# A change to a kernel

A Trainium2 kernel in raw Bass. Each change is traced through the code before it is run; then its result is given, and at the end why.

## The inputs

From the reference program:

~~~python
kernel_name = 'mk_dlrm_tower_d1_rec_r8_851d7a'
~~~

The reference program's inputs, by name, type and shape:

~~~text
dense_ctx: float32 [2048, 16]
ids: int32 [2048, 40]
tbl_0: float32 [1000, 64]
tbl_1: float32 [12500, 64]
tbl_2: float32 [1250, 64]
tbl_3: float32 [1250, 64]
tbl_4: float32 [125000, 64]
tbl_5: float32 [12500, 64]
tbl_6: float32 [12500, 64]
tbl_7: float32 [1000, 64]
tbl_8: float32 [125000, 64]
tbl_9: float32 [12500, 64]
tbl_10: float32 [1000, 64]
tbl_11: float32 [1000, 64]
tbl_12: float32 [1000, 64]
tbl_13: float32 [125000, 64]
tbl_14: float32 [1000, 64]
tbl_15: float32 [1250, 64]
tbl_16: float32 [1250, 64]
tbl_17: float32 [12500, 64]
tbl_18: float32 [1000, 64]
tbl_19: float32 [1250, 64]
tbl_20: float32 [1000, 64]
tbl_21: float32 [1000, 64]
tbl_22: float32 [1250, 64]
tbl_23: float32 [12500, 64]
tbl_24: float32 [1250, 64]
tbl_25: float32 [12500, 64]
tbl_26: float32 [12500, 64]
tbl_27: float32 [1000, 64]
tbl_28: float32 [1250, 64]
tbl_29: float32 [1000, 64]
tbl_30: float32 [1000, 64]
tbl_31: float32 [1000, 64]
tbl_32: float32 [1000, 64]
tbl_33: float32 [1000, 64]
tbl_34: float32 [1000, 64]
tbl_35: float32 [1000, 64]
tbl_36: float32 [1000, 64]
tbl_37: float32 [1000, 64]
tbl_38: float32 [1000, 64]
tbl_39: float32 [1000, 64]
W_top1: float32 [796, 512]
b_top1: float32 [512]
W_top2: float32 [512, 256]
b_top2: float32 [256]
W_top3: float32 [256, 1]
L0_rec_param: float32 [64, 780, 64]
~~~

## The kernel

This version passes the check below.

~~~python
from contextlib import ExitStack
from itertools import product
import concourse.bass as bass
import numpy as np
from concourse import mybir
F32 = mybir.dt.float32
I32 = mybir.dt.int32
ALU = mybir.AluOpType
ACT = mybir.ActivationFunctionType
AX = mybir.AxisListType
P = 128
FIELDS = 40
E = 64
B = 2048
CH = 512
NCH = B // CH
BT = CH // P
DENSE = 16
H1, H2 = 512, 256
DUOS = FIELDS // 2
FIELD_AT = list(range(34, 40)) + list(range(34))
HOT = [0, 1, 2]
WARMING = 5
ACT_ONES = [3, 5, 9, 11, 15]
VOCAB = 1000
PIECES = 8
PIECE = VOCAB // PIECES
MOST = PIECE // 16 * 16
ROWS = 8
ROW_DUOS = [[0, 1, 2, 3], [4, 5, 6, 7]]
KEPT = ROW_DUOS[0] + ROW_DUOS[1]
HALVES = len(ROW_DUOS)
SIDE = ROWS // 2
BATCH = 4
NB = FIELDS * FIELDS // 32
NU = BATCH * NB
class Chunk:
    def __init__(self, second, dve_sums, order, pool_sums=()):
        self.samples = [(m, 0) for m in range(SIDE, DUOS)] + [(m, 1) for m in range(second, DUOS)]
        self.samples.sort()
        self.field_units = []
        for m in range(DUOS):
            done = [d for x, h in self.samples if x == m for d in ROW_DUOS[h]]
            self.field_units += [("full", m, k) for k in range(m) if k not in done]
            if m % 2:
                self.field_units.append(("diag", m - 1, m))
        self.nf = len(self.field_units) // BATCH
        self.ns = len(self.samples)
        self.dve_sums = dve_sums
        self.pool_sums = list(pool_sums)
        self.act_sums = [i for i in range(self.ns) if i not in dve_sums and i not in pool_sums]
        self.batches = []
        for n, x in enumerate(order):
            self.batches.append(("fields" if x == "f" else "samples", order[:n].count(x)))
        self.at = {x: n for n, x in enumerate(self.batches)}
        assert self.batches[-1] == ("fields", self.nf - 1) and order.count("s") == self.ns and len(order) == NB
        self.first = {}
        self.last = {}
        for u in range(NU):
            kind, x = self.batches[u // BATCH]
            used = self.field_units[BATCH * x + u % BATCH][1:] if kind == "fields" else self.samples[x][:1]
            for d in used:
                self.last[d] = u
            for d in range(max(used) + 1):
                self.first.setdefault(d, u)
        self.fgroups = -(-self.nf // 8)
        self.sgroups = -(-self.ns // 8)
        self.groups = [(kind, g) for g in range(4) for kind in ("fields", "samples")]
        self.groups = [x for x in self.groups if x[1] < (self.fgroups if x[0] == "fields" else self.sgroups)]
        ends = [("samples", self.sgroups - 1), ("fields", self.fgroups - 1)]
        self.groups = [x for x in self.groups if x not in ends] + ends
        self.group_no = {x: n for n, x in enumerate(self.groups)}
KINDS = [
    Chunk(second=16, dve_sums=[1, 5, 8, 11, 15, 18], order="ffssfffsffsfsfsffsfsffsfsfsffsfsffsfsfsffsfsffsfsf"),
    Chunk(second=14, dve_sums=[2, 5, 7, 9, 11, 14, 16, 19], order="ffsfsffsfsfsfsfsffsfsfsfsfsfsffsfsfsfsfsffsfsfsfsf"),
    Chunk(second=10, dve_sums=[0, 3, 6, 8, 9, 13, 15], order="ffssfffsssfsfsfsfsfssfsfsfsfsfsffsssfsfsfsfssfsfsf", pool_sums=[17, 19, 22, 24]),
]
KIND_OF = [0, 1, 1, 2]
CHUNKS = [KINDS[x] for x in KIND_OF]
FIELDS_BEFORE = [sum(x.nf for x in CHUNKS[:c]) for c in range(NCH)]
QUADS = BATCH // 2
SLOTS = 16
GROUP_BATCHES = SLOTS // QUADS
PER_GROUP = P // (2 * ROWS)
NG = 7
DENSE_ROW = P - DENSE
for _kind in KINDS:
    assert len(_kind.groups) == NG and 2 * ROWS * _kind.ns <= P * _kind.sgroups - DENSE
ZGROUPS_BEFORE = [sum(x.fgroups for x in CHUNKS[:c]) for c in range(NCH + 1)]
SGROUPS_BEFORE = [sum(x.sgroups for x in CHUNKS[:c]) for c in range(NCH)]
ALL_SGROUPS = [(c, g) for c in range(NCH) for g in range(CHUNKS[c].sgroups)]
SUM_PLACES = 2
RING = 3
PROD = 6
DPROD = 5
APROD = 6
POOL_PROD = 4
POOL_LATE = 10
FOLDS = 5
SLACK = 1
LAYER_BATCHES = (9, 14, 19, 24, 29, 35, 41)
RAW = 4
STAGE = 4
ZS = 9
TURN = 10
LEAD = 12
FIRST_LEAD = 4
SUM_AT = {}
for _c in range(NCH):
    for _b, (_kind, _x) in enumerate(CHUNKS[_c].batches):
        if _kind == "fields" and (_c, _x) != (NCH - 1, CHUNKS[_c].nf - 1):
            _next = CHUNKS[_c].batches[(_b + 1) % NB][0]
            SUM_AT[NU * _c + BATCH * _b + (6 if _next == "samples" else 5)] = (_c, _x)
def apart(at):
    return not any(at - 4 <= x <= at for x in SUM_AT)
AUX_AT = {}
DUO_AT = {}
_at = -TURN
for _c in range(NCH):
    _first = CHUNKS[_c].first
    _early = min(_first[_d] - TURN * _d for _d in range(DUOS))
    for _d in range(DUOS):
        _at = max(_at + TURN - 1, NU * _c + TURN * _d + _early - (LEAD if _c else FIRST_LEAD))
        _at = max(0, min(_at, NU * _c + _first[_d]))
        DUO_AT[_c, _d] = _at
        if _at < NU * _c + _first[_d] - 4:
            DUO_AT[_c, _d] = next((_at + u for u in (0, 1, -1, 2, -2, 3) if apart(_at + u)), _at)
        AUX_AT.setdefault(DUO_AT[_c, _d], []).append(("duo", _c, _d))
def clear(at):
    return not any(at - 5 < x < at + 4 for x in AUX_AT)
def place(at, use):
    AUX_AT.setdefault(next((u for u in range(at, at + 12) if clear(u)), at), []).append(use)
BACK_AT = (3, 5, 6)
for _at, _d in zip(BACK_AT, HOT):
    AUX_AT.setdefault(_at, []).append(("back", 0, _d))
LAYERS = [("h1", 0), ("h1", 1), ("h1", 2), ("h1", 3), ("h2", 0), ("h2", 1), ("y", 0)]
for _c in range(NCH - 1):
    for _b, (_x, _n) in zip(LAYER_BATCHES, LAYERS):
        place(NU * (_c + 1) + BATCH * _b, (_x, _c, _n))
REDUCE_AT = {}
ROOM = {"h1": 5, "h2": 3}
_waiting = []
for _n in range(NCH * NU):
    _c, _u = divmod(_n, NU)
    _kind, _x = CHUNKS[_c].batches[_u // BATCH]
    if _kind == "samples" and _x in CHUNKS[_c].dve_sums:
        _waiting.append((_c, _x, _u % BATCH))
    _room = (_n in SUM_AT) + sum(ROOM.get(x[0], 0) for x in AUX_AT.get(_n + 1, ()))
    if _n == NCH * NU - 1 or len(_waiting) == DPROD:
        _room = max(_room, len(_waiting) if _n == NCH * NU - 1 else 1)
    for _ in range(min(_room, len(_waiting))):
        REDUCE_AT.setdefault(_n, []).append(_waiting.pop(0))
ACT_AT = {}
_at = 0
for _c in range(NCH):
    for _i in CHUNKS[_c].act_sums:
        for _t in range(BATCH):
            _at = max(_at + 3, 4 * (NB * _c + CHUNKS[_c].at["samples", _i] + 1) + 2 * _t + SLACK)
            ACT_AT.setdefault(_at // 4, []).append((_c, _i, _t))
_last = {}
for _n, _sums in ACT_AT.items():
    for _c, _i, _t in _sums:
        _last[_c, _i // PER_GROUP] = max(_last.get((_c, _i // PER_GROUP), 0), BATCH * _n + 6)
for _n, _sums in REDUCE_AT.items():
    for _c, _i, _t in _sums:
        _last[_c, _i // PER_GROUP] = max(_last.get((_c, _i // PER_GROUP), 0), _n + 4)
for _i in CHUNKS[-1].pool_sums:
    _x = NCH - 1, _i // PER_GROUP
    _last[_x] = max(_last.get(_x, 0), NU * (NCH - 1) + BATCH * CHUNKS[-1].at["samples", _i] + 3 + POOL_LATE)
for _c, _g in sorted(_last):
    if (_c, _g) != (NCH - 1, CHUNKS[-1].sgroups - 1):
        place(_last[_c, _g], ("turn", _c, _g))
AUX = [x for at in sorted(AUX_AT) for x in AUX_AT[at]]
AUX_NO = {x: n for n, x in enumerate(AUX)}
PLACE = {}
FREED = {}
_until = []
for _c in range(NCH):
    for _d in range(0, DUOS, 2):
        _free = [n for n, last in enumerate(_until) if last + RING + 1 < DUO_AT[_c, _d]]
        _n = _free[0] if _free else len(_until)
        FREED[_c, _d] = _until[_n] if _free else None
        _until[_n : _n + 1] = [NU * _c + max(CHUNKS[_c].last[_d], CHUNKS[_c].last[_d + 1])]
        PLACE[_c, _d], PLACE[_c, _d + 1] = 2 * _n, 2 * _n + 1
PLACES = 2 * len(_until)
GATHERS = [(_c, _d) for _c in range(NCH) for _d in range(DUOS) if _c or _d not in HOT]
STAGED = [x for x in GATHERS if x[1] not in KEPT]
def pair_index(r, c):
    return r * (2 * FIELDS - 1 - r) // 2 + c - r - 1
def fm_mlp_kernel(nc, dense_t, ids_t, hot_ids, tables, param_b, W1g, b1t, W2t, b2t, W3t, out):
    out_v = out.rearrange("(a n) o -> a (n o)", n=CH)
    with ExitStack() as ctx:
        def sb(name, shape, dt=F32):
            return ctx.enter_context(nc.sbuf_tensor(name, shape, dt))
        def sem(name):
            return ctx.enter_context(nc.semaphore(name))
        ident = sb("ident", [P, P])
        sel = sb("sel", [P, 62])
        idx = sb("idx", [P, NCH, FIELDS, BT], I32)
        kept = sb("kept", [P, 2, HALVES, BT, SIDE * P])
        stage = sb("stage", [P, STAGE, BT, P])
        emb = sb("emb", [P, PLACES, CH])
        raw = sb("raw", [P, RAW, BATCH * P])
        prod = sb("prod", [P, PROD, 2, CH])
        act_prod = sb("act_prod", [P, APROD, 2, CH])
        dve_prod = sb("dve_prod", [P, DPROD, 2, CH])
        sums = sb("sums", [P, BT, SUM_PLACES * P])
        z = sb("z", [P, ZS, CH])
        W1 = sb("W1", [P, NG, H1])
        W2 = sb("W2", [P, H1 // P, H2])
        W3 = sb("W3", [P, H2 // P])
        b1 = sb("b1", [P, H1 // P])
        b2 = sb("b2", [P, H2 // P])
        h1 = sb("h1", [P, H1 // P, CH])
        h2 = sb("h2", [P, H2 // P, CH])
        y_out = h1[0:1, 0, :]
        codes = sb("codes", [P, PIECES])
        less = sb("less", [P, PIECES])
        ring = ctx.enter_context(nc.psum_tensor("ring", [P, RING, 2, CH], F32))
        z_ps = ctx.enter_context(nc.psum_tensor("z_ps", [P, CH], F32))
        aux = ctx.enter_context(nc.psum_tensor("aux", [P, CH], F32))
        first_idx_loaded = sem("first_idx_loaded")
        idx_loaded = sem("idx_loaded")
        ids_loaded = sem("ids_loaded")
        ids_cast = sem("ids_cast")
        ids_zero = sem("ids_zero")
        rows_made = sem("rows_made")
        ids_spread = sem("ids_spread")
        hot_loaded = [sem(f"hot_loaded{i}") for i in range(len(HOT))]
        codes_made = sem("codes_made")
        codes_negated = sem("codes_negated")
        dve_ones = sem("dve_ones")
        act_ones = sem("act_ones")
        act_offs = sem("act_offs")
        act_ids_copied = sem("act_ids_copied")
        hot_used = sem("hot_used")
        consts_loaded = sem("consts_loaded")
        next_W1_loaded = sem("next_W1_loaded")
        consts_made = sem("consts_made")
        ident_zero = sem("ident_zero")
        sel_zero = sem("sel_zero")
        sums_zero = sem("sums_zero")
        pool_waited = sem("pool_waited")
        kept_gathered = [[sem(f"kept_gathered{i}_{j}") for j in range(len(KEPT))] for i in range(2)]
        stage_gathered = [sem(f"stage_gathered{i}") for i in range(STAGE)]
        raw_loaded = [sem(f"raw_loaded{i}") for i in range(RAW)]
        unit_ready = sem("unit_ready")
        prod_done = sem("prod_done")
        act_reduced = sem("act_reduced")
        dve_reduced = sem("dve_reduced")
        pool_folded = sem("pool_folded")
        pool_reduced = sem("pool_reduced")
        group_summed = sem("group_summed")
        z_saved = sem("z_saved")
        dense_loaded = sem("dense_loaded")
        aux_ready = sem("aux_ready")
        aux_saved = sem("aux_saved")
        tail_ready = sem("tail_ready")
        tail_saved = sem("tail_saved")
        stored = sem("stored")
        def staged(c, d):
            if d in KEPT:
                half, at = divmod(KEPT.index(d), SIDE)
                return kept[:, c % 2, half, :, P * at : P * at + P], kept_gathered[c % 2][KEPT.index(d)], (
                    c // 2 - (d in HOT and c % 2 == 0)
                )
            n = STAGED.index((c, d))
            return stage[:, n % STAGE, :, :], stage_gathered[n % STAGE], n // STAGE
        def hot_table(j, side):
            at = j * 2 * CH + side * PIECES * E
            return act_prod.rearrange("p a b n -> p (a b n)")[0:PIECE, at : at + PIECES * E]
        def hot_side(side):
            return slice(E * side, E * side + len(HOT))
        hot_ids_i = h1.bitcast(I32)[:, 2, :]
        hot_ids_f = h1[:, 3, :]
        hot_rows = h1[:, 0, :].rearrange("p (j n) -> p j n", n=P)
        def act_ids(j):
            return dve_prod[0:PIECE, j, 1, :]
        def act_tmp(n):
            return dve_prod[0:PIECE, n % 2, 0, :]
        def spread_id(j, side):
            return ring[:, j, side, :]
        def one_hot(side, k):
            return (kept[0:PIECE, 1, k // BT, k % BT, :], z[0:PIECE, k, :])[side]
        def z_place(c, kind, g):
            return (NG * c + CHUNKS[c].group_no[kind, g]) % ZS
        def z_tenant(c, kind, g):
            return (NG * c + CHUNKS[c].group_no[kind, g] - ZS) // NG
        def sampled(c, i, t):
            if i in CHUNKS[c].pool_sums:
                return BT * CHUNKS[c].pool_sums.index(i) + t
            if i in CHUNKS[c].dve_sums:
                return BT * (sum(len(x.dve_sums) for x in CHUNKS[:c]) + CHUNKS[c].dve_sums.index(i)) + t
            return BT * (sum(len(x.act_sums) for x in CHUNKS[:c]) + CHUNKS[c].act_sums.index(i)) + t
        def dve_group_end(c, g):
            mine = sum(1 for i in CHUNKS[c].dve_sums if i < PER_GROUP * (g + 1))
            return BT * (sum(len(x.dve_sums) for x in CHUNKS[:c]) + mine)
        def act_group_end(c, g):
            mine = sum(1 for i in CHUNKS[c].act_sums if i < PER_GROUP * (g + 1))
            return BT * (sum(len(x.act_sums) for x in CHUNKS[:c]) + mine)
        def pool_group_end(c, g):
            return BT * sum(1 for i in CHUNKS[c].pool_sums if i < PER_GROUP * (g + 1))
        def pool_prod(n):
            half, t = divmod(n % POOL_PROD, 2)
            return kept[:, NCH % 2, half, 2 * t : 2 * t + 2, :]
        def field_prod(c, j, t):
            return prod[:, (BATCH * (FIELDS_BEFORE[c] + j) + t) % PROD, :, :]
        def sums_place(c, g):
            return P * ((SGROUPS_BEFORE[c] + g) % SUM_PLACES)
        def sums_of(c, i):
            at = sums_place(c, i // PER_GROUP) + 2 * ROWS * (i % PER_GROUP)
            return slice(at, at + 2 * ROWS)
        def sums_tenant(c, i):
            n = SGROUPS_BEFORE[c] + i // PER_GROUP - SUM_PLACES
            return ALL_SGROUPS[n] if n >= 0 else None
        def h1_bank(m):
            return ring[:, (NCH * NU - RING + m // 2) % RING, m % 2, :]
        def h2_bank(m):
            return ring[:, (NCH * NU - 1) % RING, m, :]
        block = ctx.enter_context(nc.Block())
        @block.sync
        def _(sp):
            def load_weights(n):
                if n >= RAW:
                    sp.wait_ge(unit_ready, BATCH * (n - RAW + 1))
                sp.dma_start(raw[:, n % RAW, :], param_b[NB * KIND_OF[n // NB] + n % NB]).then_inc(raw_loaded[n % RAW], 16)
            def load_dense(c):
                tenant = z_tenant(c, "samples", CHUNKS[c].sgroups - 1)
                if tenant >= 0:
                    sp.wait_ge(aux_ready, AUX_NO["h1", tenant, H1 // P - 1] + 1)
                else:
                    sp.wait_ge(aux_ready, AUX_NO["duo", 0, HOT[-1]] + 1)
                sp.dma_start(
                    z[DENSE_ROW:, z_place(c, "samples", CHUNKS[c].sgroups - 1), :], dense_t[:, CH * c : CH * c + CH]
                ).then_inc(dense_loaded, 16)
            sp.dma_start(idx[:, 0, :, :], ids_t[:, 0, :, :]).then_inc(first_idx_loaded, 16)
            for side in range(2):
                sp.dma_start(hot_ids_i[hot_side(side)], hot_ids[side]).then_inc(ids_loaded, 16)
            for j, d in enumerate(HOT):
                for side in range(2):
                    whole = tables[2 * d + side].rearrange("(p k) e -> p (k e)", k=PIECES)
                    for at, to in ((0, MOST), (MOST, PIECE)):
                        sp.dma_start(hot_table(j, side)[at:to], whole[at:to]).then_inc(hot_loaded[j], 16)
            for n in range(RAW):
                load_weights(n)
            sp.dma_start(idx[:, 1:, :, :], ids_t[:, 1:, :, :]).then_inc(idx_loaded, 16)
            for n in range(RAW, 3 * RAW):
                load_weights(n)
            sp.dma_start(b1[:], b1t).then_inc(consts_loaded, 16)
            sp.dma_start(b2[:], b2t).then_inc(consts_loaded, 16)
            sp.dma_start(W3[:], W3t).then_inc(consts_loaded, 16)
            sp.dma_start(W1[:], W1g[0]).then_inc(consts_loaded, 16)
            sp.dma_start(W2[:], W2t).then_inc(consts_loaded, 16)
            for n in range(3 * RAW, NCH * NB):
                load_weights(n)
                if n % NB == LAYER_BATCHES[-1]:
                    load_dense(n // NB)
                c = n // NB - 1
                if n % NB == LAYER_BATCHES[-1] and c >= 0 and KIND_OF[c] != KIND_OF[c + 1]:
                    sp.wait_ge(aux_ready, AUX_NO["h1", c, H1 // P - 1] + 1)
                    sp.dma_start(W1[:], W1g[KIND_OF[c + 1]]).then_inc(next_W1_loaded, 16)
        @block.gpsimd
        def _(pool):
            pool.memset(ident[:], 0.0).then_inc(ident_zero, 1)
            pool.wait_ge(ident_zero, 1)
            pool.affine_select(
                out=ident[:], in_=ident[:], compare_op=ALU.not_equal, fill=1.0, base=0, pattern=[[-1, P]],
                channel_multiplier=1,
            ).then_inc(consts_made, 1)
            pool.iota(
                codes[:], pattern=[[1, PIECES]], base=0, channel_multiplier=PIECES, allow_small_or_imprecise_dtypes=True
            ).then_inc(codes_made, 1)
            pool.wait_ge(first_idx_loaded, 16)
            pool.sem_inc(pool_waited, 1)
            for n, (c, d) in enumerate(GATHERS):
                to, landed, times = staged(c, d)
                if n == DUOS - len(HOT):
                    pool.wait_ge(idx_loaded, 16)
                    pool.wait_ge(aux_ready, AUX_NO["duo", 0, HOT[-1]] + 1)
                if d in KEPT:
                    if c >= 2:
                        pool.wait_ge(prod_done, NU * (c - 2) + BATCH * (CHUNKS[c - 2].at["samples", CHUNKS[c - 2].ns - 1] + 1))
                elif STAGED.index((c, d)) >= STAGE:
                    tenant = STAGED[STAGED.index((c, d)) - STAGE]
                    pool.wait_ge(aux_ready, AUX_NO["duo", tenant[0], tenant[1]] + 1)
                for i, (f, t) in enumerate(product((2 * d, 2 * d + 1), range(BT))):
                    if n and i == (0 if c else 1):
                        _, landed_last, times_last = staged(*GATHERS[n - 1])
                        pool.wait_ge(landed_last, 16 * 2 * BT * (times_last + 1))
                        pool.sem_inc(pool_waited, 1)
                    pool.indirect_dma_start(
                        to[:, t, E * (f % 2) : E * (f % 2) + E], None, tables[f],
                        bass.IndirectOffsetOnAxis(ap=idx[:, c, f, t : t + 1], axis=0),
                    ).then_inc(landed, 16)
            for n, (i, t) in enumerate(product(CHUNKS[NCH - 1].pool_sums, range(BT))):
                c = NCH - 1
                pool.wait_ge(aux_ready, AUX_NO["turn", sums_tenant(c, i)[0], sums_tenant(c, i)[1]] + 1)
                pool.wait_ge(prod_done, NU * c + BATCH * CHUNKS[c].at["samples", i] + t + 1)
                part = pool_prod(n).rearrange("p a (j e) -> p (a j) e", e=E)
                half = E // 2
                for fold in range(FOLDS):
                    pool.tensor_tensor(
                        part[:, :, :half], part[:, :, :half], part[:, :, half : 2 * half], ALU.add
                    ).then_inc(pool_folded, 1)
                    pool.wait_ge(pool_folded, FOLDS * n + fold + 1)
                    half //= 2
                pool.tensor_tensor(sums[:, t, sums_of(c, i)], part[:, :, 0], part[:, :, 1], ALU.add).then_inc(
                    pool_reduced, 1
                )
        @block.scalar
        def _(act):
            def save_aux(kind, c, n):
                act.wait_ge(aux_ready, AUX_NO[kind, c, n] + 1)
                if kind == "duo":
                    if n % 2 == 0 and FREED[c, n] is not None:
                        act.wait_ge(prod_done, FREED[c, n] + 1)
                    act.activation(emb[:, PLACE[c, n], :], aux[:], ACT.Copy).then_inc(aux_saved, 1)
                elif kind == "back":
                    act.activation(staged(c, n)[0], aux.rearrange("p (t n) -> p t n", n=P), ACT.Copy).then_inc(aux_saved, 1)
                elif kind == "turn":
                    if z_tenant(c, "samples", n) >= 0:
                        act.wait_ge(aux_ready, AUX_NO["h1", z_tenant(c, "samples", n), H1 // P - 1] + 1)
                    rows = DENSE_ROW if n == CHUNKS[c].sgroups - 1 else P
                    act.activation(z[0:rows, z_place(c, "samples", n), :], aux[0:rows, :], ACT.Copy).then_inc(aux_saved, 1)
                elif kind == "h1":
                    if (c, n) == (0, 0):
                        act.wait_ge(consts_loaded, 16 * 5)
                    elif n == 0:
                        act.wait_ge(stored, 16 * c)
                    act.activation(h1[:, n, :], aux[:], ACT.Relu, bias=b1[:, n : n + 1]).then_inc(aux_saved, 1)
                elif kind == "h2":
                    act.activation(h2[:, n, :], aux[:], ACT.Relu, bias=b2[:, n : n + 1]).then_inc(aux_saved, 1)
                else:
                    act.activation(y_out, aux[0:1, :], ACT.Copy).then_inc(aux_saved, 1)
                    act.wait_ge(aux_saved, AUX_NO[kind, c, n] + 1)
                    act.dma_start(out_v[c : c + 1, :], y_out).then_inc(stored, 16)
            def save_z(c, g):
                act.wait_ge(group_summed, ZGROUPS_BEFORE[c] + g + 1)
                if z_tenant(c, "fields", g) >= 0:
                    act.wait_ge(aux_ready, AUX_NO["h1", z_tenant(c, "fields", g), H1 // P - 1] + 1)
                act.activation(z[:, z_place(c, "fields", g), :], z_ps[:], ACT.Copy).then_inc(z_saved, 1)
            def reduce(c, i, t):
                tenant = sums_tenant(c, i)
                if tenant is None:
                    act.wait_ge(sums_zero, 1)
                else:
                    act.wait_ge(aux_ready, AUX_NO["turn", tenant[0], tenant[1]] + 1)
                act.wait_ge(prod_done, NU * c + BATCH * CHUNKS[c].at["samples", i] + t + 1)
                for j in range(2 * ROWS):
                    at = E * (j % ROWS)
                    part = act_prod[:, sampled(c, i, t) % APROD, j // ROWS, at : at + E]
                    at = sums_of(c, i).start + j
                    op = act.activation(part, part, ACT.Copy, accum_out=sums[:, t, at : at + 1])
                op.then_inc(act_reduced, 1)
            for j in range(len(HOT)):
                act.wait_ge(ids_spread, 2 * j + 2)
                act.activation(act_ids(j), spread_id(j, 1)[0:PIECE], ACT.Copy).then_inc(act_ids_copied, 1)
            act.wait_ge(act_ids_copied, len(HOT))
            act.wait_ge(codes_negated, 1)
            for n in range(len(HOT) * len(ACT_ONES) + 1):
                if n < len(HOT) * len(ACT_ONES):
                    j, m = divmod(n, len(ACT_ONES))
                    k = ACT_ONES[m] // 2
                    if n >= 2:
                        act.wait_ge(act_ones, n - 1)
                    act.activation(act_tmp(n), act_ids(j), ACT.Abs, bias=less[0:PIECE, k : k + 1]).then_inc(act_offs, 1)
                if n == 0:
                    continue
                j, m = divmod(n - 1, len(ACT_ONES))
                i = ACT_ONES[m]
                if j and i == 2 * PIECES - 1:
                    act.wait_ge(aux_ready, AUX_NO["duo", 0, HOT[j - 1]] + 1)
                elif j:
                    act.wait_ge(hot_used, (2 * PIECES - 1) * (j - 1) + i + 1)
                act.wait_ge(act_offs, n)
                act.activation(one_hot(1, i // 2), act_tmp(n - 1), ACT.Relu, bias=1.0, scale=-1.0).then_inc(act_ones, 1)
                if j and m == 0:
                    save_aux("duo", 0, HOT[j - 1])
            for n in range(NCH * NB):
                for x in ACT_AT.get(n, ()):
                    reduce(*x)
                for u in range(BATCH * n, BATCH * n + BATCH):
                    for kind, c, i in AUX_AT.get(u, ()):
                        if (kind, c) != ("duo", 0) or i not in HOT[:-1]:
                            save_aux(kind, c, i)
                    if u in SUM_AT:
                        c, j = SUM_AT[u]
                        if j % GROUP_BATCHES == GROUP_BATCHES - 1 or j == CHUNKS[c].nf - 1:
                            save_z(c, j // GROUP_BATCHES)
            last = NCH - 1
            for n in range(NCH * NB, max(ACT_AT) + 1):
                for x in ACT_AT.get(n, ()):
                    reduce(*x)
            save_z(last, CHUNKS[last].fgroups - 1)
            act.wait_ge(tail_ready, 1)
            act.wait_ge(stored, 16 * last)
            act.activation(
                z[0:DENSE_ROW, z_place(last, "samples", CHUNKS[last].sgroups - 1), :], aux[0:DENSE_ROW, :], ACT.Copy
            ).then_inc(tail_saved, 1)
            for m in range(H1 // P):
                act.wait_ge(tail_ready, 1 + m + 1)
                act.activation(h1[:, m, :], h1_bank(m), ACT.Relu, bias=b1[:, m : m + 1]).then_inc(
                    tail_saved, 1
                )
            for m in range(H2 // P):
                act.wait_ge(tail_ready, 1 + H1 // P + m + 1)
                act.activation(h2[:, m, :], h2_bank(m), ACT.Relu, bias=b2[:, m : m + 1]).then_inc(tail_saved, 1)
            act.wait_ge(tail_ready, 1 + H1 // P + H2 // P + 1)
            act.activation(y_out, aux[0:1, :], ACT.Copy).then_inc(tail_saved, 1)
            act.wait_ge(tail_saved, 1 + H1 // P + H2 // P + 1)
            act.dma_start(out_v[last : last + 1, :], y_out).then_inc(stored, 16)
            act.wait_ge(stored, 16 * NCH)
        @block.vector
        def _(dve):
            def reduce(c, i, t):
                tenant = sums_tenant(c, i)
                if tenant is None:
                    dve.wait_ge(sums_zero, 1)
                else:
                    dve.wait_ge(aux_ready, AUX_NO["turn", tenant[0], tenant[1]] + 1)
                dve.wait_ge(prod_done, NU * c + BATCH * CHUNKS[c].at["samples", i] + t + 1)
                made = dve_prod[:, sampled(c, i, t) % DPROD, :, :].rearrange("p a (j e) -> p (a j) e", e=E)
                dve.tensor_reduce(sums[:, t, sums_of(c, i)], made, AX.X, ALU.add).then_inc(dve_reduced, 1)
            dve.memset(hot_ids_f, 0.0).then_inc(ids_zero, 1)
            dve.wait_ge(consts_made, 1)
            for side in range(2):
                rows = slice(E * side, E * side + E)
                dve.tensor_copy(
                    hot_rows[rows], ident[rows, E * side : E * side + BT].unsqueeze(2).to_broadcast([E, BT, P])
                ).then_inc(rows_made, 1)
            dve.wait_ge(ids_zero, 1)
            dve.wait_ge(ids_loaded, 16 * 2)
            for side in range(2):
                dve.tensor_copy(hot_ids_f[hot_side(side)], hot_ids_i[hot_side(side)]).then_inc(ids_cast, 1)
            dve.memset(sel[:], 0.0).then_inc(sel_zero, 1)
            dve.wait_ge(sel_zero, 1)
            dve.memset(sel[0:E, 30:31], 1.0).then_inc(consts_made, 1)
            dve.memset(sel[E:P, 31:32], 1.0).then_inc(consts_made, 1)
            dve.wait_ge(codes_made, 1)
            dve.tensor_scalar(less[:], codes[:], -1.0, None, ALU.mult).then_inc(codes_negated, 1)
            for j in range(len(HOT)):
                for k, side in product(range(PIECES), range(2)):
                    i = 2 * k + side
                    if i in ACT_ONES:
                        continue
                    if j and i == 2 * PIECES - 1:
                        dve.wait_ge(aux_ready, AUX_NO["duo", 0, HOT[j - 1]] + 1)
                    elif j:
                        dve.wait_ge(hot_used, (2 * PIECES - 1) * (j - 1) + i + 1)
                    if k == 0 and side == 0:
                        dve.wait_ge(ids_spread, 2 * j + 1)
                    elif k == 0:
                        dve.wait_ge(act_ids_copied, j + 1)
                    dve.tensor_scalar(
                        one_hot(side, k), spread_id(j, side)[0:PIECE], codes[0:PIECE, k : k + 1], None, ALU.is_equal
                    ).then_inc(dve_ones, 1)
            dve.memset(sums[:], 0.0).then_inc(sums_zero, 1)
            for n in range(NCH * NU):
                c, u = divmod(n, NU)
                kind, x = CHUNKS[c].batches[u // BATCH]
                t = u % BATCH
                dve.wait_ge(unit_ready, n + 1)
                if kind == "fields":
                    shape, m, k = CHUNKS[c].field_units[BATCH * x + t]
                    if shape == "full":
                        by = emb[:, PLACE[c, k] : PLACE[c, k] + 1, :].to_broadcast([P, 2, CH])
                    else:
                        by = emb[:, PLACE[c, m] : PLACE[c, m] + 2, :]
                    to = field_prod(c, x, t)
                else:
                    by = kept[:, c % 2, CHUNKS[c].samples[x][1], t : t + 1, :].to_broadcast([P, 2, CH])
                    if (c, x, t) == (0, 0, 0):
                        dve.wait_ge(aux_saved, AUX_NO["back", 0, HOT[-1]] + 1)
                    made = sampled(c, x, t)
                    if x in CHUNKS[c].act_sums:
                        if made >= APROD:
                            dve.wait_ge(act_reduced, made - APROD + 1)
                        to = act_prod[:, made % APROD, :, :]
                    elif x in CHUNKS[c].pool_sums:
                        if made >= POOL_PROD:
                            dve.wait_ge(pool_reduced, made - POOL_PROD + 1)
                        to = pool_prod(made)
                    else:
                        if made >= DPROD:
                            dve.wait_ge(dve_reduced, made - DPROD + 1)
                        to = dve_prod[:, made % DPROD, :, :]
                dve.tensor_tensor(to, ring[:, n % RING, :, :], by, ALU.mult).then_inc(prod_done, 1)
                for x in REDUCE_AT.get(n, ()):
                    reduce(*x)
        @block.tensor
        def _(pe):
            def layer1(to, c, m, groups):
                for g in groups:
                    mm = pe.matmul(
                        to, W1[:, g, P * m : P * m + P], z[:, (NG * c + g) % ZS, :], start=(g == 0), stop=(g == NG - 1)
                    )
                return mm
            def layer2(to, m, groups):
                for g in groups:
                    mm = pe.matmul(
                        to, W2[:, g, P * m : P * m + P], h1[:, g, :], start=(g == 0), stop=(g == H1 // P - 1)
                    )
                return mm
            def layer3(to, groups):
                for g in groups:
                    mm = pe.matmul(to, W3[:, g : g + 1], h2[:, g, :], start=(g == 0), stop=(g == H2 // P - 1))
                return mm
            def turn_sums(c, g):
                pe.wait_ge(act_reduced, act_group_end(c, g))
                pe.wait_ge(dve_reduced, dve_group_end(c, g))
                if pool_group_end(c, g):
                    pe.wait_ge(pool_reduced, pool_group_end(c, g))
                for t in range(BT):
                    mm = pe.transpose(aux[:, P * t : P * t + P], sums[:, t, sums_place(c, g) : sums_place(c, g) + P], ident[:])
                return mm
            def spare_bank(kind, c, n):
                no = AUX_NO[kind, c, n]
                if no:
                    pe.wait_ge(aux_saved, no)
                if kind == "duo" and c == 0 and n in HOT:
                    j = HOT.index(n)
                    pe.wait_ge(hot_loaded[j], 16 * 4)
                    for k, side in product(range(PIECES), range(2)):
                        i = 2 * k + side
                        if i in ACT_ONES:
                            pe.wait_ge(act_ones, len(ACT_ONES) * j + ACT_ONES.index(i) + 1)
                        else:
                            before = sum(1 for x in ACT_ONES if x < i)
                            pe.wait_ge(dve_ones, (2 * PIECES - len(ACT_ONES)) * j + i - before + 1)
                        mm = pe.matmul(
                            aux[E * side : E * side + E, :], hot_table(j, side)[:, E * k : E * k + E],
                            one_hot(side, k), start=(k == 0), stop=(k == PIECES - 1),
                        )
                        if (k, side) != (PIECES - 1, 1):
                            mm.then_inc(hot_used, 1)
                elif kind == "duo":
                    source, landed, times = staged(c, n)
                    pe.wait_ge(landed, 16 * 2 * BT * (times + 1))
                    for t in range(BT):
                        mm = pe.transpose(aux[:, P * t : P * t + P], source[:, t, :], ident[:])
                elif kind == "back":
                    for t in range(BT):
                        mm = pe.transpose(
                            aux[:, P * t : P * t + P], emb[:, PLACE[c, n], P * t : P * t + P], ident[:]
                        )
                elif kind == "turn":
                    mm = turn_sums(c, n)
                elif kind == "h1":
                    if n == 0:
                        pe.wait_ge(consts_loaded, 16 * 5)
                        pe.wait_ge(dense_loaded, 16 * (c + 1))
                        if KIND_OF[c]:
                            pe.wait_ge(next_W1_loaded, 16 * KIND_OF[c])
                    mm = layer1(aux[:], c, n, range(NG))
                elif kind == "h2":
                    mm = layer2(aux[:], n, range(H1 // P))
                else:
                    mm = layer3(aux[0:1, :], range(H2 // P))
                mm.then_inc(aux_ready, 1)
            def make_unit(n):
                c, u = divmod(n, NU)
                kind, x = CHUNKS[c].batches[u // BATCH]
                t = u % BATCH
                at = n // BATCH
                if t == 0:
                    pe.wait_ge(raw_loaded[at % RAW], 16 * (at // RAW + 1))
                newest = max([d for d in range(DUOS) if CHUNKS[c].first[d] == u], default=0)
                if newest:
                    pe.wait_ge(aux_saved, AUX_NO["duo", c, newest] + 1)
                if n >= RING:
                    pe.wait_ge(prod_done, n - RING + 1)
                if kind == "fields":
                    shape, m, k = CHUNKS[c].field_units[BATCH * x + t]
                    odd = m if shape == "full" else k
                    w = raw[:, at % RAW, P * t : P * t + P]
                    pe.matmul(ring[:, n % RING, 0, :], w[0:E], emb[0:E, PLACE[c, m], :], start=True, stop=True)
                    pe.matmul(
                        ring[:, n % RING, 1, :], w[E:P], emb[E:P, PLACE[c, odd], :], start=True, stop=True
                    ).then_inc(unit_ready, 1)
                else:
                    columns = emb[:, PLACE[c, CHUNKS[c].samples[x][0]], P * t : P * t + P]
                    pe.matmul(ring[:, n % RING, 0, :], columns[0:E], raw[0:E, at % RAW, :], start=True, stop=True)
                    pe.matmul(
                        ring[:, n % RING, 1, :], columns[E:P], raw[E:P, at % RAW, :], start=True, stop=True
                    ).then_inc(unit_ready, 1)
            def sum_batch(c, j):
                pe.wait_ge(prod_done, NU * c + BATCH * (CHUNKS[c].at["fields", j] + 1))
                g = j // GROUP_BATCHES
                if j % GROUP_BATCHES == 0 and c + g:
                    pe.wait_ge(z_saved, ZGROUPS_BEFORE[c] + g)
                for i in range(QUADS):
                    slot = (QUADS * j + i) % SLOTS
                    for q in range(4):
                        mm = pe.matmul(
                            z_ps[32 * q : 32 * q + 32, :], sel[:, 30 - 2 * slot : 62 - 2 * slot],
                            field_prod(c, j, 2 * i + q // 2)[:, q % 2, :],
                            start=(slot == 0), stop=(slot == SLOTS - 1 or (j == CHUNKS[c].nf - 1 and i == QUADS - 1)),
                        )
                if j % GROUP_BATCHES == GROUP_BATCHES - 1 or j == CHUNKS[c].nf - 1:
                    mm.then_inc(group_summed, 1)
            pe.wait_ge(consts_made, 1)
            for _ in range(WARMING):
                pe.matmul(aux[:, 0:P], ident[:], ident[:], start=True, stop=True)
            pe.wait_ge(rows_made, 2)
            pe.wait_ge(ids_cast, 2)
            for j, side in product(range(len(HOT)), range(2)):
                half = slice(E * side, E * side + E)
                pe.matmul(
                    spread_id(j, side), hot_rows[half, j, :], hot_ids_f[half], start=True, stop=True
                ).then_inc(ids_spread, 1)
            pe.wait_ge(consts_made, 3)
            for n in range(NCH * NU):
                for kind, c, i in AUX_AT.get(n, ()):
                    spare_bank(kind, c, i)
                make_unit(n)
                if n in SUM_AT:
                    sum_batch(*SUM_AT[n])
            last = NCH - 1
            pe.wait_ge(z_saved, ZGROUPS_BEFORE[NCH] - 1)
            pe.wait_ge(aux_saved, len(AUX))
            if KIND_OF[last]:
                pe.wait_ge(next_W1_loaded, 16 * KIND_OF[last])
            for m in range(H1 // P - 1):
                if m == 0:
                    pe.wait_ge(prod_done, NCH * NU - 2)
                elif m == 1:
                    sum_batch(last, CHUNKS[last].nf - 1)
                layer1(h1_bank(m), last, m, range(NG - 2))
            turn_sums(last, CHUNKS[last].sgroups - 1).then_inc(tail_ready, 1)
            m = H1 // P - 1
            layer1(h1_bank(m), last, m, range(NG - 2))
            pe.wait_ge(tail_saved, 1)
            pe.wait_ge(dense_loaded, 16 * NCH)
            for m in range(H1 // P):
                layer1(h1_bank(m), last, m, range(NG - 2, NG)).then_inc(tail_ready, 1)
            for m in range(H2 // P):
                if m == 0:
                    for g in range(H1 // P):
                        pe.wait_ge(tail_saved, 1 + g + 1)
                        mm = layer2(h2_bank(m), m, [g])
                else:
                    mm = layer2(h2_bank(m), m, range(H1 // P))
                mm.then_inc(tail_ready, 1)
            for g in range(H2 // P):
                pe.wait_ge(tail_saved, 1 + H1 // P + g + 1)
                mm = layer3(aux[0:1, :], [g])
            mm.then_inc(tail_ready, 1)
def kernel(**inputs):
    import concourse.bacc as bacc
    from concourse.bass_utils import run_bass_kernel_spmd
    nc = bacc.Bacc("TRN2", target_bir_lowering=False, num_devices=1)
    W = {k: np.asarray(v) for k, v in inputs.items()}
    param = W["L0_rec_param"]
    param_b = np.zeros((len(KINDS), NB, 2, E, BATCH, 2, E), param.dtype)
    W1g = np.zeros((len(KINDS), P, NG, H1), W["W_top1"].dtype)
    def pair(r, c):
        a, b = FIELD_AT[r], FIELD_AT[c]
        return pair_index(min(a, b), max(a, b))
    def of_pair(r, c):
        w = param[:, pair(r, c)]
        return w if FIELD_AT[r] < FIELD_AT[c] else w.T
    for n, b in product(range(len(KINDS)), range(NB)):
        kind, x = KINDS[n].batches[b]
        for i, side in product(range(BATCH), range(2)):
            if kind == "samples":
                for h in range(2):
                    m, half = KINDS[n].samples[x]
                    r, c = 2 * ROW_DUOS[half][i] + h, 2 * m + side
                    param_b[n, b, side, :, i, h] = of_pair(r, c)
                    g, row = divmod(2 * ROWS * x + ROWS * side + 2 * i + h, P)
                    W1g[n, row, KINDS[n].group_no["samples", g]] = W["W_top1"][pair(r, c)]
                continue
            shape, m, k = KINDS[n].field_units[BATCH * x + i]
            q, j = divmod(2 * (BATCH * x + i) + side, 4)
            g, slot = divmod(q, SLOTS)
            for h in range(2):
                row = 32 * j + 2 * slot + h
                if shape == "full":
                    r, c = 2 * k + h, 2 * m + side
                    param_b[n, b, side, :, i, h] = of_pair(r, c)
                elif side == 0 and h == 1:
                    r, c = 2 * m, 2 * m + 1
                    param_b[n, b, side, :, i, h] = of_pair(r, c).T
                elif side == 1 and h == 0:
                    r, c = 2 * k, 2 * k + 1
                    param_b[n, b, side, :, i, h] = of_pair(r, c)
                else:
                    continue
                W1g[n, row, KINDS[n].group_no["fields", g]] = W["W_top1"][pair(r, c)]
    for n, chunk in enumerate(KINDS):
        W1g[n, DENSE_ROW:, chunk.group_no["samples", chunk.sgroups - 1]] = W["W_top1"][-DENSE:]
    ids = W["ids"][:, FIELD_AT]
    hot_fields = [2 * d + side for d in HOT for side in range(2)]
    arrays = {
        "dense_t": np.ascontiguousarray(W["dense_ctx"].T),
        "ids_t": np.ascontiguousarray(ids.reshape(NCH, BT, P, FIELDS).transpose(2, 0, 3, 1)),
        "hot_ids": np.ascontiguousarray(ids[:CH, hot_fields].reshape(CH, len(HOT), 2).transpose(2, 1, 0)),
        "param_b": param_b.reshape(len(KINDS) * NB, P, BATCH * P),
        "W1g": W1g,
        "b1t": np.ascontiguousarray(W["b_top1"].reshape(H1 // P, P).T),
        "W2t": np.ascontiguousarray(W["W_top2"].reshape(H1 // P, P, H2).transpose(1, 0, 2)),
        "b2t": np.ascontiguousarray(W["b_top2"].reshape(H2 // P, P).T),
        "W3t": np.ascontiguousarray(W["W_top3"].reshape(H2 // P, P).T),
    }
    for f in range(FIELDS):
        arrays[f"tbl_{f}"] = np.ascontiguousarray(W[f"tbl_{f}"])
    ap = {
        name: nc.dram_tensor(name, a.shape, mybir.dt.from_np(a.dtype), kind="ExternalInput").ap()
        for name, a in arrays.items()
    }
    out = nc.dram_tensor("out", (B, 1), F32, kind="ExternalOutput").ap()
    tables = [ap[f"tbl_{f}"] for f in FIELD_AT]
    fm_mlp_kernel(
        nc, ap["dense_t"], ap["ids_t"], ap["hot_ids"], tables, ap["param_b"], ap["W1g"], ap["b1t"], ap["W2t"],
        ap["b2t"], ap["W3t"], out,
    )
    r = run_bass_kernel_spmd(nc, [arrays], core_ids=[0])
    return r.results[0]["out"]
~~~

## The check

Each version is built for the chip and then run in the instruction-level simulator with its race detector on. The run must end, and the outputs must be finite and agree with the reference within bounds. A version can fail by a data race, a semaphore race, a deadlock, NaN or inf, wrong values, a read of memory that it has not written, or a refusal by the build. The simulator fills memory that was never written with NaN and refuses most reads of bytes that still belong to an earlier tile.

## Change 1, to the kernel above

~~~diff
--- before.py
+++ after.py
@@ -171,6 +171,13 @@
     if (_c, _g) != (NCH - 1, CHUNKS[-1].sgroups - 1):
         place(_last[_c, _g], ("turn", _c, _g))
 AUX = [x for at in sorted(AUX_AT) for x in AUX_AT[at]]
+WITHIN = {}
+for _at, _uses in sorted(AUX_AT.items()):
+    _kind, _c, _d = _uses[0]
+    if len(_uses) == 1 and _kind == "duo" and (_c or _d not in HOT) and _at < NU * _c + CHUNKS[_c].first[_d]:
+        if _at in (NU * _c + x for x in CHUNKS[_c].first.values()):
+            continue
+        WITHIN[_at] = _c, _d
 AUX_NO = {x: n for n, x in enumerate(AUX)}
 PLACE = {}
 FREED = {}
@@ -255,6 +262,7 @@
         dense_loaded = sem("dense_loaded")
         aux_ready = sem("aux_ready")
         aux_saved = sem("aux_saved")
+        half_turned = sem("half_turned")
         tail_ready = sem("tail_ready")
         tail_saved = sem("tail_saved")
         stored = sem("stored")
@@ -657,6 +665,13 @@
                 else:
                     mm = layer3(aux[0:1, :], range(H2 // P))
                 mm.then_inc(aux_ready, 1)
+            def turn_half(c, d, side):
+                source, _, _ = staged(c, d)
+                rows = slice(E * side, E * side + E)
+                for t in range(BT):
+                    at = P * t + E * side
+                    mm = pe.transpose(aux[:, at : at + E], source[rows, t, :], ident[rows, rows])
+                return mm
             def make_unit(n):
                 c, u = divmod(n, NU)
                 kind, x = CHUNKS[c].batches[u // BATCH]
@@ -672,17 +687,27 @@
                 if kind == "fields":
                     shape, m, k = CHUNKS[c].field_units[BATCH * x + t]
                     odd = m if shape == "full" else k
-                    w = raw[:, at % RAW, P * t : P * t + P]
-                    pe.matmul(ring[:, n % RING, 0, :], w[0:E], emb[0:E, PLACE[c, m], :], start=True, stop=True)
-                    pe.matmul(
-                        ring[:, n % RING, 1, :], w[E:P], emb[E:P, PLACE[c, odd], :], start=True, stop=True
-                    ).then_inc(unit_ready, 1)
+                    fixed = [raw[E * i : E * i + E, at % RAW, P * t : P * t + P] for i in range(2)]
+                    moved = [emb[E * i : E * i + E, PLACE[c, d], :] for i, d in enumerate((m, odd))]
                 else:
-                    columns = emb[:, PLACE[c, CHUNKS[c].samples[x][0]], P * t : P * t + P]
-                    pe.matmul(ring[:, n % RING, 0, :], columns[0:E], raw[0:E, at % RAW, :], start=True, stop=True)
-                    pe.matmul(
-                        ring[:, n % RING, 1, :], columns[E:P], raw[E:P, at % RAW, :], start=True, stop=True
-                    ).then_inc(unit_ready, 1)
+                    d = CHUNKS[c].samples[x][0]
+                    fixed = [emb[E * i : E * i + E, PLACE[c, d], P * t : P * t + P] for i in range(2)]
+                    moved = [raw[E * i : E * i + E, at % RAW, :] for i in range(2)]
+                banks = [ring[:, n % RING, i, :] for i in range(2)]
+                if n not in WITHIN:
+                    pe.matmul(banks[0], fixed[0], moved[0], start=True, stop=True)
+                    pe.matmul(banks[1], fixed[1], moved[1], start=True, stop=True).then_inc(unit_ready, 1)
+                    return
+                duo = WITHIN[n]
+                if AUX_NO[("duo",) + duo]:
+                    pe.wait_ge(aux_saved, AUX_NO[("duo",) + duo])
+                _, landed, times = staged(*duo)
+                pe.wait_ge(landed, 16 * 2 * BT * (times + 1))
+                pe.matmul(banks[1], fixed[1], moved[1], start=True, stop=True)
+                turn_half(*duo, 0).then_inc(half_turned, 1)
+                pe.matmul(banks[0], fixed[0], moved[0], start=True, stop=True).then_inc(unit_ready, 1)
+                pe.wait_ge(half_turned, list(WITHIN).index(n) + 1)
+                turn_half(*duo, 1).then_inc(aux_ready, 1)
             def sum_batch(c, j):
                 pe.wait_ge(prod_done, NU * c + BATCH * (CHUNKS[c].at["fields", j] + 1))
                 g = j // GROUP_BATCHES
@@ -711,7 +736,8 @@
             pe.wait_ge(consts_made, 3)
             for n in range(NCH * NU):
                 for kind, c, i in AUX_AT.get(n, ()):
-                    spare_bank(kind, c, i)
+                    if n not in WITHIN:
+                        spare_bank(kind, c, i)
                 make_unit(n)
                 if n in SUM_AT:
                     sum_batch(*SUM_AT[n])
~~~

### Trace

1. The diff, hunk by hunk.
- Hunk 1 builds `WITHIN`, a map from unit number to `(c, d)`. It holds units whose only aux use is a gathered duo, placed earlier than that duo's first use and not on a `first` unit.
- Hunk 2 adds the semaphore `half_turned`.
- Hunk 3 adds `turn_half`: four transposes per side into `aux[:, at : at + E]` from `source[rows, t, :]`, with `ident[rows, rows]`.
- Hunk 4 rewrites the operands as `fixed`, `moved`, `banks`. For `WITHIN` units it interleaves the two ring matmuls with the two halves. It touches `aux_saved`, `landed`, `unit_ready`, `half_turned`, `aux_ready`.
- Hunk 5 skips `spare_bank` at `WITHIN` units.

2. Is `WITHIN` empty? `DUO_AT[c, d]` is capped at `NU*c + first[d]` and otherwise lies `LEAD` (12) or `FIRST_LEAD` (4) units or more ahead of it, less small shifts. For chunks 1 to 3 many duos therefore meet `_at < NU*c + first[d]`. `place` steers the layers and turns away from occupied units, so many entries have `len(_uses) == 1`. The new path runs.

3. Operand rewrite for plain units. In the fields case `fixed[i]` is `raw[64i:64i+64, at%RAW, 128t:128t+128]`, equal to the old `w[0:E]` and `w[E:P]`. `moved` uses `m` for side 0 and `odd` for side 1, as before. In the samples case `fixed` is the old `columns` halves and `moved` the `raw` halves. Order and the `unit_ready` increment are unchanged, so these units compute the same thing.

4. Values of `turn_half`. `source` is `[128 samples, BT, 128 features]`. The old transpose wrote `aux[f, 128t + s] = source[s, t, f]` for all s in 0..127.
- Side 0, t = 0: input `source[0:64, 0, :]`, shape [64, 128]; output `aux[:, 0:64]`, shape [128, 64].
- Side 0, t = 3: columns 384..447.
- Side 1, t = 0: samples 64..127 go to columns 64..127. At t = 3 they go to 448..511.
The union covers all 512 columns once, with `aux[f, 128t + 64*side + s'] = source[64*side + s', t, f]`, which is the old layout. `ident[64:128, 64:128]` is a 64×64 identity.

5. Legality. Input and identity both start at partition 0 for side 0 and at 64 for side 1. The Trainium skill, "TensorE: Matmul & The Clock Gate", requires the row tile to match the operands' start partition at 0/32/64/96, and it does here. The output starts at PSUM partition 0 with 128 partitions and 64 fp32 columns at byte offsets that are multiples of 256, inside one bank. The contraction is 64 rows on both operands. All operands are fp32 SBUF inputs or an fp32 PSUM output.

6. Written-bits. Each transpose clears the bits of the bank but not the data, then overwrites its own 64 columns. None of the eight accumulates, so earlier columns keep their values. Later users of `aux` (`layer1`, `layer2`, `layer3`) begin with `start=(g == 0)`, which resets the bits for them.

7. Do two row tiles write one bank together? The Trainium skill, "PSUM — Partial Sum Buffer", states that writes from different row tiles into one bank collide unless software orders them. The TensorE sequence in a `WITHIN` unit is:
- `banks[1]` from rows 64..127;
- side 0 into `aux` from rows 0..63;
- `banks[0]` from rows 0..63;
- the wait on `half_turned`;
- side 1 into `aux` from rows 64..127.
The only pair sharing a bank across row tiles is side 0 and side 1 on `aux`. The increment sits on the last side-0 transpose. The skill's TensorE page states that matmuls start and end in program order, so one increment on the last covers all four. `pe.wait_ge(half_turned, ...)` separates the two halves.

8. Count of `half_turned`. `WITHIN` is filled over `sorted(AUX_AT.items())`, so its keys ascend, as does the loop over n. The first such unit increments to 1 and waits for 1, the tenth increments to 10 and waits for 10, and the last waits for `len(WITHIN)`. One producer increments in order, so only one increment can meet each wait.

9. Neighbours across units. `ring[:, s, 0]` and `ring[:, s, 1]` are separate 2 KiB banks: 6 ring banks, plus `z_ps` and `aux`, make 8. After side 1, the next unit writes a ring bank or `z_ps`. The next write to `aux` waits `aux_saved >= no`, which follows the ScalarE copy, which follows `aux_ready`. A ring slot is reused only after `prod_done >= n - RING + 1`, and that wait still precedes both matmuls.

10. Does `unit_ready` still cover both banks? It now rides on the `banks[0]` matmul, issued after `banks[1]`. By the same in-order completion, `banks[1]` has ended when it fires. It is still one increment per unit, so `dve.wait_ge(unit_ready, n + 1)` and `sp.wait_ge(unit_ready, BATCH*(n-RAW+1))` keep their meaning. Both reads of `raw` end before the increment, so the reload cannot overtake them.

11. Waits that left with `spare_bank`. There were two for a gathered duo: `aux_saved >= no` and `landed >= 16*2*BT*(times+1)`, which is 128 for the first use. Both reappear before the first write to `aux`. `aux_ready` is incremented once per use, on the last side-1 transpose, after all eight reads of `source`. The Pool wait that guards refilling `stage` therefore still follows every read. The order of uses matches `AUX`, since each `WITHIN` unit holds exactly one use.

12. Can the move deadlock? The transposes now come after the waits at the top of `make_unit(n)`: `raw_loaded`, `aux_saved` for `newest`, and `prod_done >= n - 2`.
- `newest` is non-zero only when `u` is a `first` value. The `continue` removes such units, tested with the duo's chunk. If unit n belongs to the previous chunk, its `newest` duo was placed at or before n with a different use; since n has one use, that duo sits at an earlier unit and is already turned.
- `prod_done >= n - 2` needs VectorE units up to n - 3. Those wait on `act_reduced`, `dve_reduced`, `pool_reduced`, or the back saves. ScalarE issues the reductions for batch n//4 before that batch's saves, and this duo's save comes at u = n. The `ACT_AT` reductions needed for unit n - 3 are six products older. If one of them were queued behind this save, unit n itself was already gated by `prod_done` only after `spare_bank`, so this case is new. `ACT_AT` places a reduction about one batch after its product, with a spacing of 3 units per reduction, so it can lag. A cycle needs the reduction for product `made - 6` to be scheduled in a batch later than n//4 while product `made` is at unit n - 3 or earlier. With ScalarE samples spaced among field batches and VectorE samples, six products span well over one batch, which likely covers the lag. The full table was not enumerated, so a small doubt remains.
- `raw_loaded` at t = 0 depends on SP. SP may block in `load_dense` or the `W1` reload on `aux_ready` for `h1` of an earlier chunk, placed near batch 24 and waited at batch 41. These precede n in `AUX`.

13. Space. One more semaphore, about 65 in all. No SBUF or PSUM growth.

14. Weighing. Values, layout and counts match the old path. The riskiest new access is the side-1 write into `aux` from row tile 64 after the side-0 writes from row tile 0, closed by `pe.wait_ge(half_turned, list(WITHIN).index(n) + 1)`. The remaining doubts are the partly enumerated cycle through `act_reduced` in step 12 and a builder check on the half-height transpose. Neither follows from the printed lines. The version is expected to pass.

Verdict before the run: it passes the check (chance of passing: 77 in 100).

### Result

The version passed the check.

## Why change 1 passed

A near version failed with a data race:

~~~text
PsumBankConflict: PSUM bank conflict (core 0): PE WRITE(aux) and the earlier PE WRITE(aux) both use PSUM bank 7, partitions 0-31, and nothing orders them: the earlier instruction is PE instruction #258 and engine PE is only synchronized with PE instructions through #249. PSUM collision: two Tensor Engine matmuls from different row tiles (stationary operands at SBUF partitions 0 and 64, tiling mode 64x128) write the same PSUM bank quadrant (partitions 0-127 and 0-127) without ordering. The PE array runs different row tiles of one tiling mode concurrently; on trn2 this is NRT error 1004 (PSUM_COLLISION) at 4 or more fp32 columns per matmul and silently wrong sums at 1-2 columns.
[cut]
~~~

From that version to this one:

~~~diff
--- before.py
+++ after.py
@@ -173,5 +173,5 @@
 AUX = [x for at in sorted(AUX_AT) for x in AUX_AT[at]]
 WITHIN = {}
-for _at, _uses in AUX_AT.items():
+for _at, _uses in sorted(AUX_AT.items()):
     _kind, _c, _d = _uses[0]
     if len(_uses) == 1 and _kind == "duo" and (_c or _d not in HOT) and _at < NU * _c + CHUNKS[_c].first[_d]:
@@ -263,4 +263,5 @@
         aux_ready = sem("aux_ready")
         aux_saved = sem("aux_saved")
+        half_turned = sem("half_turned")
         tail_ready = sem("tail_ready")
         tail_saved = sem("tail_saved")
@@ -704,6 +705,7 @@
                 pe.wait_ge(landed, 16 * 2 * BT * (times + 1))
                 pe.matmul(banks[1], fixed[1], moved[1], start=True, stop=True)
-                turn_half(*duo, 0)
+                turn_half(*duo, 0).then_inc(half_turned, 1)
                 pe.matmul(banks[0], fixed[0], moved[0], start=True, stop=True).then_inc(unit_ready, 1)
+                pe.wait_ge(half_turned, list(WITHIN).index(n) + 1)
                 turn_half(*duo, 1).then_inc(aux_ready, 1)
             def sum_batch(c, j):
~~~

The weak spot is `aux`, one PSUM bank that `turn_half` now writes from two row tiles: side 0 reads `source` from SBUF partition 0, side 1 from partition 64. The deciding rule is stated in the message and in the Trainium skill, "PSUM — Partial Sum Buffer": TensorE writes from different row tiles of one tiling mode into one bank quadrant collide unless software orders them, and issue order is not enough. The old transposes spanned all 128 rows, so only one row tile wrote `aux`.

The near version lacked `.then_inc(half_turned, 1)` and `pe.wait_ge(half_turned, list(WITHIN).index(n) + 1)`. Its message names two PE writes to `aux`, bank 7, with stationary operands at partitions 0 and 64; the earlier, #258, lies beyond the last synchronized instruction, #249. These are likely a side-0 and a side-1 transpose of one unit. Disjoint columns and the `banks[0]` matmul between them did not order the pair.

The `sorted` keeps the wait count right: the index in `WITHIN` equals the number of earlier increments only if its keys ascend with `n` (an unsorted version with the wait: not run). One increment on the last transpose rests on in-order completion, from the skill's "TensorE: Matmul & The Clock Gate". The chip was not run.

The trace in hindsight. The forecast was right. Step 7 decided it by finding the two row tiles on `aux` and the `half_turned` wait; step 8 tied the count to `sorted`. Step 13's "about 65 in all" is close: there are 35 single semaphores plus 3 + 16 + 4 + 4 = 27 in lists, 62, and 63 with `half_turned`. Step 12 rested on an estimate of the lag in `ACT_AT`, which it did not enumerate. The result settles both doubts of step 14 for this check: no cycle through `act_reduced`, and the build accepts the half-height transpose. The message confirms step 2, that the new path runs.

To carry over. When a full-height matmul or transpose is split into halves read from SBUF partitions 0 and 64 that write one PSUM bank quadrant, check for a completion increment and a wait, or an explicit drain, between the halves, even where their columns are disjoint. Check also that a wait value taken from a position in a table follows issue order.
